# Attention and FFN schedule rework: earlier softmax rows, deferred weight centring, last bias folded into block 1, high/low residual split read in place, finer final output

A Trainium2 kernel in raw Bass for eight cores, reviewed for correctness before it was run.

## The reference

~~~python
import numpy as np
import jax
import jax.numpy as jnp
def _softmax(x, axis=-1):
    return jax.nn.softmax(x, axis=axis)
def _gelu(x):
    return jax.nn.gelu(x, approximate=True)
def _silu(x):
    return jax.nn.silu(x)
def _sigmoid(x):
    return jax.nn.sigmoid(x)
def _layernorm(x, axis=-1, eps=1e-5):
    m = jnp.mean(x, axis=axis, keepdims=True)
    v = jnp.var(x, axis=axis, keepdims=True)
    return (x - m) / jnp.sqrt(v + eps)
def _scatter_add(tgt, idx, src, axis=0):
    return tgt.at[idx].add(src)
def _segment_sum(src, seg, n):
    return jax.ops.segment_sum(src, seg, n)
kernel_name = 'mk_seq_postln_d1_jaxref_1024_00b8c5'
def setup_inputs(seed: int = 0):
    np.random.seed(seed)
    _w = jnp.asarray
    def _L0_attn_setup():
        import jax, jax.numpy as jnp
        import numpy as np
        import math
        E = 1024
        B, T = (8, 2048)
        key = jax.random.key(seed)
        ks = jax.random.split(key, 7)
        s = 1.0 / math.sqrt(E)
        return {'X': jax.random.normal(ks[0], (B, T, E), dtype=jnp.float32), 'Wq': jax.random.uniform(ks[1], (E, E), jnp.float32, -s, s), 'bq': jax.random.uniform(ks[2], (E,), jnp.float32, -s, s), 'Wk': jax.random.uniform(ks[3], (E, E), jnp.float32, -s, s), 'bk': jax.random.uniform(ks[4], (E,), jnp.float32, -s, s), 'Wv': jax.random.uniform(ks[5], (E, E), jnp.float32, -s, s), 'bv': jax.random.uniform(ks[6], (E,), jnp.float32, -s, s)}
    _L0_attn_in = _L0_attn_setup()
    def _L0_ffn_setup():
        import jax, jax.numpy as jnp
        import numpy as np
        GROUP = 16
        EPS = 1e-05
        def _dequant(q, scale):
            w = q.astype(jnp.float32) / 7.5 - 1.0
            return w * jnp.repeat(scale, GROUP, axis=1)
        def _qlora_linear(x, q, scale, bias, la, lb):
            w = _dequant(q, scale)
            base = jnp.einsum('btd,od->bto', x, w) + bias
            lora = jnp.einsum('btr,or->bto', jnp.einsum('btd,rd->btr', x, la), lb)
            return base + lora
        def _layernorm(x, g, b):
            mu = jnp.mean(x, axis=-1, keepdims=True)
            var = jnp.mean(jnp.square(x - mu), axis=-1, keepdims=True)
            return (x - mu) * jax.lax.rsqrt(var + EPS) * g + b
        key = jax.random.key(seed)
        ks = jax.random.split(key, 6)
        D, R, B, T = (1024, 32, 8, 4096)
        x = jax.random.normal(ks[0], (B, T, D), dtype=jnp.float32)
        qweights = jax.random.randint(ks[1], (6, D, D), 0, 16, dtype=jnp.int32)
        scales = jax.random.uniform(ks[2], (6, D, D // GROUP), dtype=jnp.float32)
        biases = jax.random.normal(ks[3], (6, D), dtype=jnp.float32) * 0.02
        lora_a = jax.random.normal(ks[4], (6, R, D), dtype=jnp.float32) * 0.02
        lora_b = jax.random.normal(ks[5], (6, D, R), dtype=jnp.float32) * 0.02
        ln_gamma = jnp.ones((3, D), dtype=jnp.float32)
        ln_beta = jnp.zeros((3, D), dtype=jnp.float32)
        return {'x': x, 'qweights': qweights, 'scales': scales, 'biases': biases, 'lora_a': lora_a, 'lora_b': lora_b, 'ln_gamma': ln_gamma, 'ln_beta': ln_beta}
    _L0_ffn_in = _L0_ffn_setup()
    _d = {
        "L0_attn_X": _L0_attn_in["X"],
        "L0_attn_Wq": _L0_attn_in["Wq"],
        "L0_attn_bq": _L0_attn_in["bq"],
        "L0_attn_Wk": _L0_attn_in["Wk"],
        "L0_attn_bk": _L0_attn_in["bk"],
        "L0_attn_Wv": _L0_attn_in["Wv"],
        "L0_attn_bv": _L0_attn_in["bv"],
        "L0_ffn_qweights": _L0_ffn_in["qweights"],
        "L0_ffn_scales": _L0_ffn_in["scales"],
        "L0_ffn_biases": _L0_ffn_in["biases"],
        "L0_ffn_lora_a": _L0_ffn_in["lora_a"],
        "L0_ffn_lora_b": _L0_ffn_in["lora_b"],
        "L0_ffn_ln_gamma": _L0_ffn_in["ln_gamma"],
        "L0_ffn_ln_beta": _L0_ffn_in["ln_beta"],
    }
    _x0 = _d["L0_attn_X"]
    _d["L0_attn_X"] = jax.random.normal(jax.random.fold_in(jax.random.key(seed), 1), (16, 2048, 1024), dtype=_x0.dtype)
    del _x0
    return _d
def reference(L0_attn_X, L0_attn_Wq, L0_attn_bq, L0_attn_Wk, L0_attn_bk, L0_attn_Wv, L0_attn_bv, L0_ffn_qweights, L0_ffn_scales, L0_ffn_biases, L0_ffn_lora_a, L0_ffn_lora_b, L0_ffn_ln_gamma, L0_ffn_ln_beta):
    def _L0_attn_ref(X, Wq, bq, Wk, bk, Wv, bv):
        import jax, jax.numpy as jnp
        import numpy as np
        import math
        E = 1024
        B, T = (8, 2048)
        q = jnp.einsum('bte,fe->btf', X, Wq) + bq
        k = jnp.einsum('bte,fe->btf', X, Wk) + bk
        v = jnp.einsum('bte,fe->btf', X, Wv) + bv
        scores = jnp.einsum('bie,bje->bij', q, k) / math.sqrt(E)
        i = jnp.arange(scores.shape[-2])[:, None]
        j = jnp.arange(scores.shape[-1])[None, :]
        scores = jnp.where(j > i, -jnp.inf, scores)
        attn = jax.nn.softmax(scores, axis=-2)
        return jnp.einsum('bij,bje->bie', attn, v)
    def _L0_ffn_ref(x, qweights, scales, biases, lora_a, lora_b, ln_gamma, ln_beta):
        import jax, jax.numpy as jnp
        import numpy as np
        GROUP = 16
        EPS = 1e-05
        def _dequant(q, scale):
            w = q.astype(jnp.float32) / 7.5 - 1.0
            return w * jnp.repeat(scale, GROUP, axis=1)
        def _qlora_linear(x, q, scale, bias, la, lb):
            w = _dequant(q, scale)
            base = jnp.einsum('btd,od->bto', x, w) + bias
            lora = jnp.einsum('btr,or->bto', jnp.einsum('btd,rd->btr', x, la), lb)
            return base + lora
        def _layernorm(x, g, b):
            mu = jnp.mean(x, axis=-1, keepdims=True)
            var = jnp.mean(jnp.square(x - mu), axis=-1, keepdims=True)
            return (x - mu) * jax.lax.rsqrt(var + EPS) * g + b
        h = x
        for blk in range(3):
            i0, i1 = (2 * blk, 2 * blk + 1)
            y = _qlora_linear(h, qweights[i0], scales[i0], biases[i0], lora_a[i0], lora_b[i0])
            y = _layernorm(y, ln_gamma[blk], ln_beta[blk])
            y = jax.nn.gelu(y, approximate=False)
            y = _qlora_linear(y, qweights[i1], scales[i1], biases[i1], lora_a[i1], lora_b[i1])
            h = y + h
        return h
    x = L0_attn_X
    x = _layernorm(x + _L0_attn_ref(x, L0_attn_Wq, L0_attn_bq, L0_attn_Wk, L0_attn_bk, L0_attn_Wv, L0_attn_bv), axis=-1)
    x = _layernorm(x + _L0_ffn_ref(x, L0_ffn_qweights, L0_ffn_scales, L0_ffn_biases, L0_ffn_lora_a, L0_ffn_lora_b, L0_ffn_ln_gamma, L0_ffn_ln_beta), axis=-1)
    return x
~~~

## The kernel before

This version passed the check below.

Parts that the change does not touch are left out, as marked.

~~~python
import numpy as np
import ml_dtypes
from contextlib import ExitStack
import concourse.bass as bass
import concourse.mybir as mybir
from concourse.bass_utils import run_bass_kernel_spmd
F32 = mybir.dt.float32
BF16 = mybir.dt.bfloat16
I32 = mybir.dt.int32
AF = mybir.ActivationFunctionType
ALU = mybir.AluOpType
AX = mybir.AxisListType
E = 1024
T = 2048
NSEQ = 2
EC = 8
TT = 512
EPS = 1e-5
NEG = -1.0e30
NBLK = 3
A_XT = 0
A_R0 = 8192
A_H = 10240
A_V = 18432
A_P2 = 26624
A_WV = 28928
A_BT = 33024
A_R = 37120
A_DQ = 43264
A_DO = 47360
A_BVC = 48384
A_MU = 49408
A_RS = 49920
A_SQ = 50432
A_LORA = 50944
POOL_N = 51968
F_H = (A_DQ, 2048, A_H, A_V)
F_HB = (0, 6144, A_H + 4096, A_V + 4096)
F_Y = (A_DO, A_R0, A_H + 6144, A_V + 6144)
F_W = (A_BT, A_WV)
F_RS = (A_P2, A_P2 + 512, A_LORA, A_LORA + 512)
F_SQ = A_P2 + 1024
F_XR = A_R
F_OUT = (A_R + 2048, A_R + 3072, A_R + 4096, A_R + 5120)
C_BQ, C_BK, C_FB, C_GAM, C_BET, C_ONE = 0, 8, 16, 64, 88, 112
C_N = 240
S_EPS = 0
S_U = 8
S_W = 16
S_FBC = 24
S_T = 72
S_CJ = 144
S_ROW = 160
S_DQ = 352
S_FIN = 360
S_N = 440
class Queue:
# ... lines 58 to 62 left out
    def _waits(self, after):
# ... lines 64 to 71 left out
        return todo
    def put(self, fn, *after, sig=True):
        todo = self._waits(after)
        if not sig:
# ... lines 76 to 79 left out
        return (self.sem, self.n)
    def dma(self, slot, out, in_, *after):
        todo = self._waits(after)
        slot.n += 16
        self.items.append((todo, lambda e: e.dma_start(out=out, in_=in_), slot.sem, 16))
        return (slot.sem, slot.n)
    def emit(self, e, last):
        for todo, fn, sem, by in self.items:
            for s, v in todo:
# ... lines 89 to 98 left out
def build_program():
    nc = bass.Bass("TRN2", target_bir_lowering=False)
    din = lambda n, s, d: nc.dram_tensor(n, s, d, kind="ExternalInput").ap()
# ... lines 102 to 112 left out
    out_h = nc.dram_tensor("out", [NSEQ, T, E], F32, kind="ExternalOutput").ap()
    x1s = nc.dram_tensor("x1s", [NSEQ, 4, 128, EC * TT], F32)
    weffs = nc.dram_tensor("weffs", [6, EC, 128, E], BF16)
    with ExitStack() as ctx:
        sbt = lambda n, s, d: ctx.enter_context(nc.sbuf_tensor(n, s, d))
        POOLT = sbt("POOLT", [128, POOL_N], F32)
        CF = sbt("CF", [128, C_N], F32)
        CB = sbt("CB", [128, 384], BF16)
        SM = sbt("SM", [128, S_N], F32)
        HL = sbt("HL", [128, 48], BF16)
        ps = [ctx.enter_context(nc.psum_tensor(f"ps{i}", [128, 512], F32))
# ... lines 124 to 136 left out
        def newsem():
            semn[0] += 1
            return ctx.enter_context(nc.semaphore(f"s{semn[0]}"))
# ... lines 140 to 150 left out
        pieces = []
        def after_groups(n, fn):
            due.append((groups[0] + n, fn))
            due.sort(key=lambda d: d[0])
# ... lines 155 to 165 left out
        def flush_due():
            while due:
                due.pop(0)[1]()
        def mm(out, lhsT, rhs, start, stop, *after, sig=False):
            return pe.put(lambda e: e.matmul(out, lhsT, rhs, start=start, stop=stop),
                          *after, sig=sig)
        def a_act(out, in_, func, *after, bias=0.0, scale=1.0, acc=None):
            return act.put(lambda e: e.activation(out, in_, func, bias=bias, scale=scale,
                                                  accum_out=acc), *after)
        def v_tt(out, a, b, op, *after):
            return dve.put(lambda e: e.tensor_tensor(out, a, b, op), *after)
        def v_ts(out, a, s1, s2, op0, op1, *after):
            return dve.put(lambda e: e.tensor_scalar(out, a, s1, s2, op0, op1), *after)
        def v_ts1(out, a, s1, op0, *after):
            return dve.put(lambda e: e.tensor_scalar(out, a, s1, None, op0), *after)
        def v_stt(out, a, s, b, op0, op1, *after, acc=None, rev=False):
            return dve.put(lambda e: e.scalar_tensor_tensor(
                out, a, s, b, op0, op1, accum_out=acc, reverse1=rev), *after)
# ... lines 184 to 186 left out
        WK = [b16v(A_R + o * 512, 1024) for o in range(EC)]
        WQ = [b16v(A_DQ + o * 512, 1024) for o in range(EC)]
        XT = [[b16v(A_XT + s * 2048 + c * 256, 512) for c in range(EC)] for s in range(4)]
# ... lines 190 to 200 left out
        for o in range(1, EC - 1):
            k_wq[1][o] = (s_q1.sem, s_q1.n)
        s_x = [slot() for _ in range(4)]
        def load_x(seq, ic, s, *after):
            return pool.dma(s_x[s], XT3[s], xsrc[seq][:, :, ic * TT:(ic + 1) * TT], *after)
        k_x = [load_x(0, ic, ic) for ic in range(4)]
        k_wv = [sp.dma(slot(), f32v(A_V + o * 1024, 1024), wv_t[o * 128:(o + 1) * 128, :],
                       k_x[1]) for o in range(EC)]
        k_bv = sp.dma(s_bv, f32v(A_BVC, 1024), bv_h, k_x[1])
        s_lora = slot()
        k_eps = dve.put(lambda e: e.memset(col(S_EPS), EPS))
        hlv = hl[:, 0:32].rearrange("p (w o t) -> p w o t", w=2, t=2)
        bqk = cf[:, C_BQ:C_BQ + 16].rearrange("p (w o) -> p w o", w=2)
        t1 = v_ts1(hlv[:, :, :, 0], bqk, 1.0, ALU.mult, k_cf)
        k_hl = v_tt(hlv[:, :, :, 1], bqk, hlv[:, :, :, 0], ALU.subtract, t1)
        t1 = dve.put(lambda e: e.scalar_tensor_tensor(
            sm[:, S_T:S_T + 8], cf[:, C_BQ:C_BQ + 8], 1.0, cf[:, C_BK:C_BK + 8],
            ALU.mult, ALU.mult, accum_out=col(S_T + 8)))
        b, fr = bank_take()
        mm(ps[b][:, 0:48], ones_f, cf[:, C_FB:C_FB + 48], True, True, k_cf, *fr)
        p1 = mm(ps[b][:, 48:49], ones_f, col(S_T + 8), True, True, t1, sig=True)
        t2 = dve.put(lambda e: e.tensor_reduce(
            sm[:, S_T + 16:S_T + 22], ps[b][:, 0:48].rearrange("p (w c) -> p w c", c=8),
            AX.X, ALU.add), p1)
        k_bqbk = v_ts1(col(S_T + 24), ps[b][:, 48:49], float(E), ALU.mult)
        bank_give(b, k_bqbk)
        k_fb = v_ts1(sm[:, S_FBC:S_FBC + 48], cf[:, C_FB:C_FB + 48], 1.0, ALU.mult)
        for w in (0, 2, 4):
            k_fb = v_ts1(sm[:, S_FBC + w * 8:S_FBC + w * 8 + 8], cf[:, C_FB + w * 8:C_FB + w * 8 + 8],
                         col(S_T + 16 + w), ALU.subtract, t2, k_fb)
        fbc = lambda w, c: col(S_FBC + w * 8 + c)
        gam = lambda n, c: cf[:, C_GAM + n * 8 + c:C_GAM + n * 8 + c + 1]
        bet = lambda n, c: cf[:, C_BET + n * 8 + c:C_BET + n * 8 + c + 1]
        BT = [b16v(A_BT + c * 512, 1024) for c in range(EC)]
        k_bt = [[None, None] for _ in range(EC)]
        for h in range(2):
            bk = [bank_take() for _ in range(EC)]
            for o in range(EC):
                for et in range(EC):
                    p = mm(ps[bk[et][0]][:], WK[o][:, et * 128:(et + 1) * 128],
                           WQ[o][:, h * 512:(h + 1) * 512], o == 0, o == EC - 1,
                           k_wk[o], k_wq[h][o], *(bk[et][1] if o == 0 else ()),
                           sig=o == EC - 1)
                    if o == EC - 1:
                        dst, src = BT[et][:, h * 512:(h + 1) * 512], ps[bk[et][0]][:]
                        if et % 2:
                            t = a_act(dst, src, AF.Copy, p)
                        else:
                            t = dve.put(lambda e, d=dst, s=src: e.tensor_copy(d, s), p)
                        k_bt[et][h] = t
                        bank_give(bk[et][0], t)
            groups[0] += EC
            units[0] += 64
        def small_vec(W, hoff):
            b, fr = bank_take()
            for t in range(EC):
                for o in range(EC):
                    p = mm(ps[b][:, 2 * t:2 * t + 2], W[o][:, t * 128:(t + 1) * 128],
                           hl[:, hoff + 2 * o:hoff + 2 * o + 2], o == 0, o == EC - 1,
                           k_hl, *fr, sig=(t == EC - 1 and o == EC - 1))
            return b, p
        bu, pu = small_vec(WQ, 16)
        t1 = dve.put(lambda e: e.tensor_reduce(
            sm[:, S_T + 32:S_T + 40], ps[bu][:, 0:16].rearrange("p (c t) -> p c t", t=2),
            AX.X, ALU.add), pu)
        bank_give(bu, t1)
        k_u = v_ts1(sm[:, S_U:S_U + 8], sm[:, S_T + 32:S_T + 40], 1.0 / 32, ALU.mult, t1)
        bw, pw = small_vec(WK, 0)
        t1 = dve.put(lambda e: e.tensor_reduce(
            sm[:, S_W:S_W + 8], ps[bw][:, 0:16].rearrange("p (c t) -> p c t", t=2),
            AX.X, ALU.add), pw)
        bank_give(bw, t1)
        k_w = dve.put(lambda e: e.tensor_copy(hl[:, 32:40], sm[:, S_W:S_W + 8]), t1)
        p_wqk = pw
        WV = [b16v(A_WV + c * 512, 1024) for c in range(EC)]
        k_wvc = []
        for c in range(EC):
            st = f32v(A_V + c * 1024, 1024)
            rs = col(S_ROW + c)
            t = a_act(st, st, AF.Copy, k_wv[c], acc=rs)
            t2 = v_ts1(col(S_ROW + 8 + c), rs, 1.0 / E, ALU.mult, t)
            k_wvc.append(v_ts1(WV[c], st, col(S_ROW + 8 + c), ALU.subtract, t2))
        BVC = f32v(A_BVC, 1024)
        def centre_bv(tok):
            t = a_act(BVC, BVC, AF.Copy, tok, acc=col(S_T + 26))
            t2 = v_ts1(col(S_T + 27), col(S_T + 26), 1.0 / E, ALU.mult, t)
            return v_ts1(BVC, BVC, col(S_T + 27), ALU.subtract, t2)
        k_bvc = centre_bv(k_bv)
        s_dq = [[slot(), slot()] for _ in range(2)]
        s_do = [slot(), slot()]
        dq_free = [(p_wqk,), (p_wqk,)]
        do_free = [None, None]
        dq_ld = [None, None]
        dq_ab = [None, None]
# ... lines 295 to 297 left out
        def load_lora(first, n):
            la = plb[:, 2 * A_LORA:2 * A_LORA + 1024]
            lb = plb[:, 2 * A_LORA + 1024:2 * A_LORA + 2048]
            pool.dma(s_lora, la[0:32 * n], la_h[first:first + n].rearrange("w r e -> (w r) e"),
                     lora_free[0])
            k_lora[0] = pool.dma(s_lora, lb[0:32 * n],
                                 lb_h[first:first + n].rearrange("w r e -> (w r) e"),
                                 lora_free[0])
        def dq_load(k):
            w, c, s = k // 8, k % 8, k % 2
            a = A_DQ + s * 2048
            k1 = sp.dma(s_dq[s][0], i32v(a, 1024), qw_t[w, c * 128:(c + 1) * 128, :], *dq_free[s])
            k2 = sp.dma(s_dq[s][1], f32v(a + 1024, 1024), sc_t[w, c * 128:(c + 1) * 128, :],
                        *dq_free[s])
            dq_ld[s] = (k1, k2)
        def dq_scale(k):
            s = k % 2
            a = A_DQ + s * 2048
            q = f32v(a, 1024)
            t = a_act(q, i32v(a, 1024), AF.Copy, dq_ld[s][0], bias=-1.0, scale=1.0 / 7.5)
            dq_ab[s] = pool.put(lambda e: e.tensor_tensor(q, q, f32v(a + 1024, 1024), ALU.mult),
                                t, dq_ld[s][1])
        def dq_finish(k):
# ... lines 321 to 360 left out
        V = [b16v(A_V + t * 512, 1024) for t in range(16)]
# ... lines 362 to 374 left out
        RS = f32v(A_RS, 512)
        SQ = [b16v(a, 512) for a in (A_SQ, A_SQ + 256, *(A_BVC + 256 * s for s in range(4)))]
        NSQ = len(SQ)
        RGA = (A_R0, A_R, A_R + 2048, A_R + 4096)
        RG = [f32v(a, 2048) for a in RGA]
        R = [[f32v(a + c * 512, 512) for c in range(4)] for a in RGA]
# ... lines 381 to 389 left out
        last_pv = [None]
        def h_chunk(seq, jc, xs):
            for ft in range(EC):
                b, fr = bank_take()
# ... lines 394 to 482 left out
        def z_row(row):
# ... lines 484 to 487 left out
            if nb > 1:
                t = dve.put(lambda e: e.reduce_sum(col(ro + 10), sm[:, ro + 6:ro + 6 + nb], AX.X), te)
                z = ro + 10
            t = dve.put(lambda e: e.reciprocal(col(ro + 11), col(z)), t)
            k_v[jt] = a_act(V[jt], V[jt], AF.Copy, t, k_v[jt], scale=col(ro + 11))
        def x_groups(k):
            return (2 * k) % 4, (2 * k + 1) % 4
        k_rl = {}
        def load_r(seq, ic):
            for h, g in enumerate(x_groups(4 * seq + ic)):
                k_rl[(seq, ic, h)] = sp.dma(
                    s_rl[g], RG[g].rearrange("p (c t) -> p c t", t=TT),
                    xsrc[seq][:, 4 * h:4 * h + 4, ic * TT:(ic + 1) * TT], rg_free[g])
        k_xm = {}
        def mean_x(seq, ic, xs):
            b, fr = bank_take()
            for c in range(EC):
                p = mm(ps[b][:], ones_b, XT[xs][c], c == 0, c == EC - 1, k_cb, k_x[ic],
                       *(fr if c == 0 else ()), sig=c == EC - 1)
            xt_read[xs] = p
            t = a_act(mu, ps[b][:], AF.Copy, p, *mu_free)
            bank_give(b, t)
            group_end(8)
            mb = bass.AP(POOLT, A_MU, [[POOL_N, 128], [0, 2], [1, 512]])
            mu_free.clear()
            def piece(h, g, i):
                r3 = RG[g][:, i * 1024:(i + 1) * 1024].rearrange("p (c t) -> p c t", t=TT)
                tok = pool.put(lambda e: e.tensor_tensor(r3, r3, mb, ALU.subtract),
                               t, k_rl[(seq, ic, h)])
                k_xm[(seq, ic, 2 * h + i)] = tok
                mu_free.append(tok)
            subs[:] = [lambda h=h, g=g, i=i: piece(h, g, i)
                       for h, g in enumerate(x_groups(4 * seq + ic)) for i in range(2)]
        subs = []
        def sub_piece():
            if subs:
                subs.pop(0)()
        def pv_chunk(seq, ic):
            k = 4 * seq + ic
            gs = x_groups(k)
            vb = [None]
            def var_mm(c, q, t):
                if c == 0:
                    vb[0], fr = bank_take()
                else:
                    fr = ()
                p = mm(ps[vb[0]][:], ones_b, SQ[q], c == 0, c == EC - 1, t, *fr, sig=True)
                sq_free[q] = p
                if c == EC - 1:
                    finish(p)
            def finish(p):
                while pieces:
                    pieces.pop(0)()
                t = a_act(RS, ps[vb[0]][:], AF.Ln, p, k_eps, *rs_free, bias=col(S_EPS))
                bank_give(vb[0], t)
                t = a_act(RS, RS, AF.Exp, t, scale=-0.5)
                rb = bass.AP(POOLT, A_RS, [[POOL_N, 128], [0, 2], [1, 512]])
                rs_free.clear()
                def piece(h, g, i):
                    r3 = RG[g][:, i * 1024:(i + 1) * 1024].rearrange("p (c t) -> p c t", t=TT)
                    ta = pool.put(lambda e: e.tensor_tensor(r3, r3, rb, ALU.mult), t, *k_r)
                    rs_free.append(ta)
                    if i == 1:
                        rg_free[g] = pool.dma(s_rs[g], x1s[seq, ic, :, h * 2048:(h + 1) * 2048],
                                              RG[g], ta)
                        k_x1[(seq, ic, h)] = rg_free[g]
                for h, g in enumerate(gs):
                    for i in range(2):
                        pieces.append(lambda h=h, g=g, i=i: piece(h, g, i))
            k_r = []
            for et in range(EC):
# ... lines 559 to 561 left out
                for jt in range(n):
                    lo = 128 * (jt - 4 * ic) if jt >= 4 * ic else 0
                    u += (512 - lo) / 512
                    p = mm(ps[b][:, lo:512], V[jt][:, et * 128:(et + 1) * 128], P(jt, ic, lo, 512),
                           jt == 0, jt == n - 1, k_v[jt], k_p[(jt, ic)],
                           *(fr if jt == 0 else ()), sig=jt == n - 1)
                last_pv[0] = p
                r = R[gs[et // 4]][et % 4]
                t = v_tt(r, ps[b][:], r, ALU.add, p, k_xm[(seq, ic, et // 2)])
                k_r.append(t)
                bank_give(b, t)
                q = sqn[0] % NSQ
                sqn[0] += 1
                ta = a_act(SQ[q], r, AF.Square, t, sq_free[q], k_v[15])
                after_groups(3, lambda c=et, q=q, ta=ta: var_mm(c, q, ta))
                if et == EC - 1:
                    k_r.append(ta)
                group_end(u)
                if et == 3 and 1 <= ic < 3:
                    while pieces:
                        pieces.pop(0)()
                    load_r(seq, ic + 1)
                if et == 7 and ic < 3:
                    for _ in range(4):
                        pieces.append(sub_piece)
        FH = [f32v(a, 4096) for a in F_H]
        FHs = [[f32v(F_H[t] + c * 512, 512) for c in range(EC)] for t in range(4)]
        FLO = [[b16v(F_H[t] + c * 512, 512) for c in range(EC)] for t in range(4)]
        FHB = [[b16v(F_HB[t] + c * 256, 512) for c in range(EC)] for t in range(4)]
        FY = [[b16v(F_Y[t] + c * 256, 512) for c in range(EC)] for t in range(4)]
        FW = [[b16v(F_W[s] + c * 512, 1024) for c in range(EC)] for s in range(2)]
        FRS = [f32v(a, 512) for a in F_RS]
        FSQ = [b16v(F_SQ + s * 256, 512) for s in range(5)]
        FXR = [f32v(F_XR + s * 512, 512) for s in range(4)]
        FOUT = [f32v(a, 1024) for a in F_OUT]
        s_fh = [slot() for _ in range(4)]
        s_fw = [[slot(), slot()] for _ in range(2)]
        s_xr = [slot() for _ in range(4)]
        s_out = [slot() for _ in range(4)]
        fh_free, fhb_free, fy_free = [()] * 4, [()] * 4, [()] * 4
        fw_free = [(), ()]
        k_fh, k_hb, k_fw = {}, {t: [None] * EC for t in range(4)}, {}
        def load_h(g, t):
            k_fh[t] = sp.dma(s_fh[t], FH[t], x1s[g, t], k_x1[(g, t, 0)], k_x1[(g, t, 1)],
                             *fh_free[t])
        def cast_h(t):
            for i in range(2):
                tok = dve.put(lambda e, i=i: e.tensor_copy(
                    b16v(F_HB[t] + i * 1024, 2048), f32v(F_H[t] + i * 2048, 2048)),
                    k_fh[t], *fhb_free[t])
                k_hb[t][4 * i:4 * i + 4] = [tok] * 4
        def cast_piece(t, i):
            tok = a_act(b16v(F_HB[t] + i * 512, 1024), f32v(F_H[t] + i * 1024, 1024), AF.Copy,
                        k_fh[t], *fhb_free[t])
            k_hb[t][2 * i:2 * i + 2] = [tok] * 2
        def load_w(w):
            s = w % 2
            ks = []
            for h in range(2):
                ks.append(sp.dma(s_fw[s][h],
                                 b16v(F_W[s] + h * 2048, 4096).rearrange("p (c o) -> p c o", o=E),
                                 weffs[w, 4 * h:4 * h + 4].rearrange("c p o -> p c o"),
                                 k_weff[w][6], k_weff[w][7], *fw_free[s]))
            k_fw[w] = [ks[c // 4] for c in range(EC)]
        def ffn_prefetch():
            assert not slots_bg
            fh_free[0] = dq_free[0] + dq_free[1]
            fh_free[1] = (xt_read[1], xt_read[2])
            fhb_free[0], fhb_free[1] = (xt_read[0],), (xt_read[3],)
            fw_free[0], fw_free[1] = (p_hlast[0],), (p_vlast[0],)
            load_h(0, 0)
            load_w(0)
            load_h(0, 1)
            load_w(1)
            after_groups(8, lambda: cast_h(0))
            after_groups(10, lambda: late_cast())
        def late_cast():
            fhb_free[1] = (xt_read[3],)
            cast_h(1)
        p_hlast, p_vlast = [None], [None]
# ... lines 642 to 646 left out
        for n in range(49):
            slots_bg.append((200 + 40.0 * n, lambda n=n: dq_slot(n)))
        for seq in range(NSEQ):
            sl = slots[seq]
            k_h = [[] for _ in range(4)]
            k_v = [None] * 16
            if seq == 0:
                for jc in range(4):
                    h_chunk(seq, jc, sl[jc])
                c_bias(seq, sl)
                load_r(0, 0)
                load_r(0, 1)
                for ic in range(4):
                    v_chunk(seq, ic, sl[ic])
            else:
                for ic in range(4):
                    h_chunk(seq, ic, sl[ic])
                    if ic == 0:
                        k_bvc = centre_bv(sp.dma(s_bv, BVC, bv_h, *sq_free))
                        load_r(1, 0)
                    if ic == 2:
                        while pieces:
                            pieces.pop(0)()
                        load_r(1, 1)
                    v_chunk(seq, ic, sl[ic])
                c_bias(seq, sl)
            k_x_next = [None] * 4
            prev = None
            mean_x(seq, 0, sl[0])
            for _ in range(4):
                pieces.append(sub_piece)
            for ic in range(4):
                if ic == 3 and seq == 1:
                    ffn_prefetch()
                for jt in (range(0, 5), range(5, 9), range(9, 13), range(13, 16))[ic]:
                    row = s_row(jt, sl)
                    if prev is not None:
                        z_row(prev)
                    prev = row
                    if seq == 0 and jt % 4 == 3:
                        k_x_next[jt // 4] = load_x(1, jt // 4, jt // 4, xt_read[jt // 4])
                if ic == 3:
                    z_row(prev)
                while subs:
                    sub_piece()
                if ic + 1 < 4:
                    mean_x(seq, ic + 1, sl[ic + 1])
                pv_chunk(seq, ic)
            if seq == 0:
                k_x = k_x_next
        p_att = last_pv[0]
        assert not slots_bg
        fh_free[2], fh_free[3] = (p_att,), (p_att,)
        fhb_free[2], fhb_free[3] = (p_att,), (p_att,)
        fy_free[0] = (do_free[0], do_free[1], p_att)
        fy_free[1] = (rg_free[0], p_att)
        fy_free[2], fy_free[3] = (p_att,), (p_att,)
        frs_free = [(p_att,)] * 4
        fsq_free = [p_att] * 5
        act_att = (act.sem, act.n)
        cnt = {"sq": 0, "rs": 0, "xr": 0, "out": 0}
        finals = []
        gel_q, gel_now, res_q = [], [], []
        credit = [0.0, 0.0]
        def pre(rate, res_rate):
            credit[0] = min(credit[0] + rate, 1.0)
            if gel_q and credit[0] >= 1.0:
                credit[0] -= 1.0
                gel_now.append(gel_q.pop(0)())
            credit[1] = min(credit[1] + res_rate, 1.0)
            if res_q and credit[1] >= 1.0:
                credit[1] -= 1.0
                gel_now.append(res_q.pop(0))
        def post():
            while gel_now:
                gel_now.pop(0)()
        def y1(t, n):
            w = 2 * n
            s = w % 2
            sb = [None]
            k_g[t] = [None] * EC
            def stat_mm(o, q, tok):
                if o == 0:
                    sb[0], fr = bank_take()
                else:
                    fr = ()
                p = mm(ps[sb[0]][:], ones_b, FSQ[q], o == 0, o == EC - 1, tok, *fr, sig=True)
                fsq_free[q] = p
                if o == EC - 1:
                    finish(p)
            def finish(p):
                i = cnt["rs"] % 4
                cnt["rs"] += 1
                assert frs_free[i] is not None
                tl = a_act(FRS[i], ps[sb[0]][:], AF.Ln, p, *frs_free[i], bias=col(S_EPS))
                bank_give(sb[0], tl)
                te = a_act(FRS[i], FRS[i], AF.Exp, tl, scale=-0.5)
                frs_free[i] = None
                def step(o):
                    tm = v_tt(FY[t][o], FY[t][o], FRS[i], ALU.mult, te)
                    if o == EC - 1:
                        frs_free[i] = (tm,)
                    def gelu():
                        k_g[t][o] = a_act(FY[t][o], FY[t][o], AF.Gelu, tm, bias=bet(n, o),
                                          scale=gam(n, o))
                    return gelu
                after_groups(1, lambda: gel_q.extend(
                    [lambda o=o: step(o) for o in range(EC)]))
            for o in range(EC):
                pre(0.625, 0.6)
                b, fr = bank_take()
                for c in range(EC):
                    p = mm(ps[b][:], FW[s][c][:, o * 128:(o + 1) * 128], FHB[t][c],
                           c == 0, c == EC - 1, k_fw[w][c], k_hb[t][c],
                           *(fr if c == 0 else ()), sig=c == EC - 1)
                late = sq_free if (cnt["sq"] == 4) else ()
                ty = a_act(FY[t][o], ps[b][:], AF.Identity, p, k_fb,
                           *(fy_free[t] if o == 0 else ()), *late, bias=fbc(w, o))
                bank_give(b, ty)
                q = cnt["sq"] % 5
                cnt["sq"] += 1
                tq = v_tt(FSQ[q], FY[t][o], FY[t][o], ALU.mult, ty, fsq_free[q])
                post()
                after_groups(3, lambda o=o, q=q, tq=tq: stat_mm(o, q, tq))
                group_end(8)
            fw_free[s] = (p,)
            fhb_free[t] = (p,)
        def gelus_of(t):
            while None in k_g[t]:
                if not gel_q and not gel_now:
                    due.pop(0)[1]()
                    continue
                if gel_q:
                    gel_now.append(gel_q.pop(0)())
                post()
        def y2(t, n, g):
            w = 2 * n + 1
            s = w % 2
            hb = [None] * EC
            gelus_of(t)
            for o in range(EC):
                pre(1.0, 0.0)
                b, fr = bank_take()
                for c in range(EC):
                    p = mm(ps[b][:], FW[s][c][:, o * 128:(o + 1) * 128], FY[t][c],
                           c == 0, c == EC - 1, k_fw[w][c], k_g[t][c],
                           *(fr if c == 0 else ()), sig=c == EC - 1)
                h = FHs[t][o]
                th = v_stt(h, ps[b][:], fbc(w, o), h, ALU.add, ALU.add, p, k_fh[t])
                bank_give(b, th)
                post()
                hb[o] = a_act(FHB[t][o], h, AF.Copy, th, *fhb_free[t])
                if n == 1:
                    q = cnt["xr"] % 4
                    cnt["xr"] += 1
                    kx = sp.dma(s_xr[q], FXR[q], x1s[g, t, :, o * 512:(o + 1) * 512],
                                *xr_free[q])
                    tr = pool.put(lambda e, h=h, q=q: e.tensor_tensor(h, h, FXR[q], ALU.add),
                                  kx, hb[o], th)
                    xr_free[q] = (tr,)
                    k_res[t][o] = tr
                group_end(8)
            k_hb[t] = hb
            fw_free[s] = (p,)
            fy_free[t] = (p,)
        def split_res(t):
            def step(o):
                r = FHs[t][o]
                ta = a_act(FHB[t][o], r, AF.Identity, k_res[t][o], *fhb_free[t], bias=fbc(5, o))
                k_hi[t][o] = ta
                k_lo[t][o] = v_stt(FLO[t][o], r, fbc(5, o), FHB[t][o], ALU.add, ALU.subtract, ta)
            res_q.extend([lambda o=o: step(o) for o in range(EC)])
        def y3(t, g):
            gelus_of(t)
            while None in k_lo[t]:
                res_q.pop(0)()
            for pair in range(2):
                i = cnt["out"] % 2
                cnt["out"] += 1
                fo = S_FIN + 40 * i
                bks, tb = [], []
                for k2 in range(4):
                    ts, h = 2 * pair + k2 // 2, k2 % 2
                    tsl = slice(ts * 128, (ts + 1) * 128)
                    pre(1.0, 0.6)
                    b, fr = bank_take()
                    for c in range(EC):
                        mm(ps[b][:], FY[t][c][:, tsl], FW[1][c][:, h * 512:(h + 1) * 512],
                           c == 0, False, k_fw[5][c], k_g[t][c], *(fr if c == 0 else ()))
                    for k in range(4):
                        c = 4 * h + k
                        o = ps[b][:, k * 128:(k + 1) * 128]
                        mm(o, FHB[t][c][:, tsl], eye_b, False, False, k_hi[t][c])
                        p = mm(o, FLO[t][c][:, tsl], eye_b, False, k == 3, k_lo[t][c], sig=k == 3)
                    bks.append(b)
                    tb.append(dve.put(lambda e, b=b, k2=k2, fo=fo: e.bn_stats(
                        sm[:, fo + 6 * k2:fo + 6 * k2 + 6], ps[b][:]), p, *fin_free[i]))
                    post()
                    if k2 % 2:
                        j = k2 // 2
                        tb.append(dve.put(lambda e, fo=fo, j=j: e.bn_aggr(
                            sm[:, fo + 24 + 2 * j:fo + 26 + 2 * j],
                            sm[:, fo + 12 * j:fo + 12 * j + 12]), *tb))
                    group_end(10)
                two = lambda a: sm[:, fo + a:fo + a + 2]
                mv = sm[:, fo + 24:fo + 28].rearrange("p (t v) -> p t v", v=2)
                mean, var = mv[:, :, 0], mv[:, :, 1]
                ve, y, a, c2, nm = (two(x) for x in (28, 30, 32, 34, 36))
                t1 = v_ts1(ve, var, EPS, ALU.add, *tb)
                yi, vi = smi[:, fo + 30:fo + 32], smi[:, fo + 28:fo + 30]
                t1 = v_ts1(yi, vi, 1, ALU.logical_shift_right, t1)
                t1 = v_ts(yi, yi, -1, 0x5f3759df, ALU.mult, ALU.add, t1)
                for _ in range(3):
                    t1 = v_stt(a, y, -0.5, y, ALU.mult, ALU.mult, t1)
                    t1 = v_tt(c2, a, ve, ALU.mult, t1)
                    t1 = v_stt(y, c2, 1.5, y, ALU.add, ALU.mult, t1)
                t1 = v_stt(nm, mean, -1.0, y, ALU.mult, ALU.mult, t1)
                fin_free[i] = []
                for j in range(2):
                    q = (2 * cnt["out"] + j) % 4
                    for h in range(2):
                        b = bks[2 * j + h]
                        ta = a_act(FOUT[q][:, h * 512:(h + 1) * 512], ps[b][:], AF.Identity, t1,
                                   *fout_free[q], bias=col(fo + 36 + j), scale=col(fo + 30 + j))
                        bank_give(b, ta)
                    fin_free[i].append(ta)
                    row0 = t * TT + (2 * pair + j) * 128
                    k_out = pool.dma(s_out[q], out_h[g, row0:row0 + 128, :], FOUT[q], ta)
                    fout_free[q] = (k_out,)
                    finals.append(k_out)
            fw_free[1] = (p,)
            fy_free[t] = (p,)
            fhb_free[t] = (p,)
            fh_free[t] = (p,)
        k_g = {}
        fin_free = [[], []]
        xr_free = [(rg_free[1],)] * 4
        fout_free = [(rg_free[2],), (rg_free[2],), (rg_free[3],), (rg_free[3],)]
        for g in range(NSEQ):
            for n in range(NBLK):
                k_res = {t: [None] * EC for t in range(4)} if n == 1 else (k_res if n else {})
                k_hi = {t: [None] * EC for t in range(4)}
                k_lo = {t: [None] * EC for t in range(4)}
                for t in range(4):
                    if g == 0 and n == 0:
                        if t == 0:
                            load_h(0, 2)
                            load_h(0, 3)
                        if t in (1, 2):
                            cast_h(t + 1)
                    y1(t, n)
                    if n == 0 and g == 0 and t == 0:
                        while pieces:
                            pieces.pop(0)()
                        xr_free = [(rg_free[1],)] * 4
                        fout_free = [(rg_free[2],), (rg_free[2],), (rg_free[3],), (rg_free[3],)]
                    if n == 2:
                        split_res(t)
# ... lines 905 to 908 left out
                for t in range(4):
                    if n < 2:
                        y2(t, n, g)
                    else:
                        y3(t, g)
                        if g == 0:
                            load_h(1, t)
                            for i in range(4):
                                after_groups(4 + i, lambda t=t, i=i: cast_piece(t, i))
                if n < 2:
                    load_w(2 * n + 3)
# ... lines 920 to 940 left out
_CACHE = {}
# ... lines 942 to 965 left out
def kernel(**inputs):
    X = np.ascontiguousarray(np.asarray(inputs["L0_attn_X"], dtype=np.float32))
# ... lines 968 to 979 left out
~~~

## The change

The change shortens stalls across the fused attention and FFN kernel. Centring of the value weights moves behind the first projections, all score rows are issued before the last two PV chunks, and residual loads and mean subtraction are re-timed with per-chunk work lists. The last FFN bias is folded into block 1's bias and subtracted again for the next block's bf16 input. The final residual is then split by reading the high halves of the fp32 words as bf16 and storing only the remainder. The very last token tile is normalised in smaller units, shared by ScalarE and VectorE, with half-row output DMAs.

~~~diff
--- before.py
+++ after.py
@@ -227,8 +227,11 @@
         k_fb = v_ts1(sm[:, S_FBC:S_FBC + 48], cf[:, C_FB:C_FB + 48], 1.0, ALU.mult)
         for w in (0, 2, 4):
             k_fb = v_ts1(sm[:, S_FBC + w * 8:S_FBC + w * 8 + 8], cf[:, C_FB + w * 8:C_FB + w * 8 + 8],
                          col(S_T + 16 + w), ALU.subtract, t2, k_fb)
+        k_fb = v_tt(sm[:, S_FBC + 24:S_FBC + 32], sm[:, S_FBC + 24:S_FBC + 32],
+                    cf[:, C_FB + 40:C_FB + 48], ALU.add, k_fb)
+        k_fb = v_ts1(sm[:, S_T + 56:S_T + 64], cf[:, C_FB + 40:C_FB + 48], -1.0, ALU.mult, k_fb)
         fbc = lambda w, c: col(S_FBC + w * 8 + c)
         gam = lambda n, c: cf[:, C_GAM + n * 8 + c:C_GAM + n * 8 + c + 1]
         bet = lambda n, c: cf[:, C_BET + n * 8 + c:C_BET + n * 8 + c + 1]
         BT = [b16v(A_BT + c * 512, 1024) for c in range(EC)]
@@ -273,20 +276,20 @@
         k_w = dve.put(lambda e: e.tensor_copy(hl[:, 32:40], sm[:, S_W:S_W + 8]), t1)
         p_wqk = pw
         WV = [b16v(A_WV + c * 512, 1024) for c in range(EC)]
         k_wvc = []
-        for c in range(EC):
-            st = f32v(A_V + c * 1024, 1024)
-            rs = col(S_ROW + c)
-            t = a_act(st, st, AF.Copy, k_wv[c], acc=rs)
-            t2 = v_ts1(col(S_ROW + 8 + c), rs, 1.0 / E, ALU.mult, t)
-            k_wvc.append(v_ts1(WV[c], st, col(S_ROW + 8 + c), ALU.subtract, t2))
         BVC = f32v(A_BVC, 1024)
+        def centre_wv():
+            for c in range(EC):
+                st = f32v(A_V + c * 1024, 1024)
+                rs = col(S_ROW + c)
+                t = a_act(st, st, AF.Copy, k_wv[c], acc=rs)
+                t2 = v_ts1(col(S_ROW + 8 + c), rs, 1.0 / E, ALU.mult, t)
+                k_wvc.append(v_ts1(WV[c], st, col(S_ROW + 8 + c), ALU.subtract, t2))
         def centre_bv(tok):
             t = a_act(BVC, BVC, AF.Copy, tok, acc=col(S_T + 26))
             t2 = v_ts1(col(S_T + 27), col(S_T + 26), 1.0 / E, ALU.mult, t)
             return v_ts1(BVC, BVC, col(S_T + 27), ALU.subtract, t2)
-        k_bvc = centre_bv(k_bv)
         s_dq = [[slot(), slot()] for _ in range(2)]
         s_do = [slot(), slot()]
         dq_free = [(p_wqk,), (p_wqk,)]
         do_free = [None, None]
@@ -515,14 +518,14 @@
                 tok = pool.put(lambda e: e.tensor_tensor(r3, r3, mb, ALU.subtract),
                                t, k_rl[(seq, ic, h)])
                 k_xm[(seq, ic, 2 * h + i)] = tok
                 mu_free.append(tok)
-            subs[:] = [lambda h=h, g=g, i=i: piece(h, g, i)
+            subs[(seq, ic)] = [lambda h=h, g=g, i=i: piece(h, g, i)
                        for h, g in enumerate(x_groups(4 * seq + ic)) for i in range(2)]
-        subs = []
-        def sub_piece():
-            if subs:
-                subs.pop(0)()
+        subs = {}
+        def sub_piece(k):
+            if subs[k]:
+                subs[k].pop(0)()
         def pv_chunk(seq, ic):
             k = 4 * seq + ic
             gs = x_groups(k)
             vb = [None]
@@ -576,18 +579,19 @@
                 after_groups(3, lambda c=et, q=q, ta=ta: var_mm(c, q, ta))
                 if et == EC - 1:
                     k_r.append(ta)
                 group_end(u)
-                if et == 3 and 1 <= ic < 3:
+                if (ic, et) in ((1, 7), (2, 5)):
                     while pieces:
                         pieces.pop(0)()
                     load_r(seq, ic + 1)
                 if et == 7 and ic < 3:
-                    for _ in range(4):
-                        pieces.append(sub_piece)
+                    after_groups(1 if ic == 0 else 3, lambda: pieces.extend(
+                        [lambda: sub_piece((seq, ic + 1))] * 4))
         FH = [f32v(a, 4096) for a in F_H]
         FHs = [[f32v(F_H[t] + c * 512, 512) for c in range(EC)] for t in range(4)]
-        FLO = [[b16v(F_H[t] + c * 512, 512) for c in range(EC)] for t in range(4)]
+        FHI = [[b16v(F_H[t] + c * 512, 1024).rearrange("p (k w) -> p k w", w=2)[:, :, 1]
+                for c in range(EC)] for t in range(4)]
         FHB = [[b16v(F_HB[t] + c * 256, 512) for c in range(EC)] for t in range(4)]
         FY = [[b16v(F_Y[t] + c * 256, 512) for c in range(EC)] for t in range(4)]
         FW = [[b16v(F_W[s] + c * 512, 1024) for c in range(EC)] for s in range(2)]
         FRS = [f32v(a, 512) for a in F_RS]
@@ -597,8 +601,9 @@
         s_fh = [slot() for _ in range(4)]
         s_fw = [[slot(), slot()] for _ in range(2)]
         s_xr = [slot() for _ in range(4)]
         s_out = [slot() for _ in range(4)]
+        s_tail = [slot(), slot()]
         fh_free, fhb_free, fy_free = [()] * 4, [()] * 4, [()] * 4
         fw_free = [(), ()]
         k_fh, k_hb, k_fw = {}, {t: [None] * EC for t in range(4)}, {}
         def load_h(g, t):
@@ -623,9 +628,10 @@
                                  weffs[w, 4 * h:4 * h + 4].rearrange("c p o -> p c o"),
                                  k_weff[w][6], k_weff[w][7], *fw_free[s]))
             k_fw[w] = [ks[c // 4] for c in range(EC)]
         def ffn_prefetch():
-            assert not slots_bg
+            while slots_bg:
+                slots_bg.pop(0)[1]()
             fh_free[0] = dq_free[0] + dq_free[1]
             fh_free[1] = (xt_read[1], xt_read[2])
             fhb_free[0], fhb_free[1] = (xt_read[0],), (xt_read[3],)
             fw_free[0], fw_free[1] = (p_hlast[0],), (p_vlast[0],)
@@ -652,8 +658,11 @@
             k_v = [None] * 16
             if seq == 0:
                 for jc in range(4):
                     h_chunk(seq, jc, sl[jc])
+                    if jc == 2:
+                        centre_wv()
+                k_bvc = centre_bv(k_bv)
                 c_bias(seq, sl)
                 load_r(0, 0)
                 load_r(0, 1)
                 for ic in range(4):
@@ -673,25 +682,27 @@
             k_x_next = [None] * 4
             prev = None
             mean_x(seq, 0, sl[0])
             for _ in range(4):
-                pieces.append(sub_piece)
+                pieces.append(lambda k=(seq, 0): sub_piece(k))
             for ic in range(4):
                 if ic == 3 and seq == 1:
                     ffn_prefetch()
-                for jt in (range(0, 5), range(5, 9), range(9, 13), range(13, 16))[ic]:
+                for jt in (range(0, 6), range(6, 10), range(10, 16), ())[ic]:
                     row = s_row(jt, sl)
                     if prev is not None:
                         z_row(prev)
                     prev = row
-                    if seq == 0 and jt % 4 == 3:
+                    if seq == 0 and jt in (3, 7, 11):
                         k_x_next[jt // 4] = load_x(1, jt // 4, jt // 4, xt_read[jt // 4])
-                if ic == 3:
+                if ic == 2:
                     z_row(prev)
-                while subs:
-                    sub_piece()
+                while subs[(seq, ic)]:
+                    sub_piece((seq, ic))
                 if ic + 1 < 4:
                     mean_x(seq, ic + 1, sl[ic + 1])
+                    if seq == 0 and ic == 2:
+                        k_x_next[3] = load_x(1, 3, 3, xt_read[3])
                 pv_chunk(seq, ic)
             if seq == 0:
                 k_x = k_x_next
         p_att = last_pv[0]
@@ -703,21 +714,21 @@
         fy_free[2], fy_free[3] = (p_att,), (p_att,)
         frs_free = [(p_att,)] * 4
         fsq_free = [p_att] * 5
         act_att = (act.sem, act.n)
-        cnt = {"sq": 0, "rs": 0, "xr": 0, "out": 0}
+        cnt = {"sq": 0, "rs": 0, "xr": 0, "out": 0, "fo": 0}
         finals = []
         gel_q, gel_now, res_q = [], [], []
         credit = [0.0, 0.0]
         def pre(rate, res_rate):
-            credit[0] = min(credit[0] + rate, 1.0)
+            credit[0] = min(credit[0] + rate, 1.75)
             if gel_q and credit[0] >= 1.0:
                 credit[0] -= 1.0
                 gel_now.append(gel_q.pop(0)())
-            credit[1] = min(credit[1] + res_rate, 1.0)
+            credit[1] = min(credit[1] + res_rate, 1.75)
             if res_q and credit[1] >= 1.0:
                 credit[1] -= 1.0
-                gel_now.append(res_q.pop(0))
+                res_q.pop(0)()
         def post():
             while gel_now:
                 gel_now.pop(0)()
         def y1(t, n):
@@ -752,9 +763,9 @@
                     return gelu
                 after_groups(1, lambda: gel_q.extend(
                     [lambda o=o: step(o) for o in range(EC)]))
             for o in range(EC):
-                pre(0.625, 0.6)
+                pre(0.75, 0.75)
                 b, fr = bank_take()
                 for c in range(EC):
                     p = mm(ps[b][:], FW[s][c][:, o * 128:(o + 1) * 128], FHB[t][c],
                            c == 0, c == EC - 1, k_fw[w][c], k_hb[t][c],
@@ -794,9 +805,13 @@
                 h = FHs[t][o]
                 th = v_stt(h, ps[b][:], fbc(w, o), h, ALU.add, ALU.add, p, k_fh[t])
                 bank_give(b, th)
                 post()
-                hb[o] = a_act(FHB[t][o], h, AF.Copy, th, *fhb_free[t])
+                if n == 1:
+                    hb[o] = a_act(FHB[t][o], h, AF.Identity, th, *fhb_free[t],
+                                  bias=col(S_T + 56 + o))
+                else:
+                    hb[o] = a_act(FHB[t][o], h, AF.Copy, th, *fhb_free[t])
                 if n == 1:
                     q = cnt["xr"] % 4
                     cnt["xr"] += 1
                     kx = sp.dma(s_xr[q], FXR[q], x1s[g, t, :, o * 512:(o + 1) * 512],
@@ -810,35 +825,35 @@
             fw_free[s] = (p,)
             fy_free[t] = (p,)
         def split_res(t):
             def step(o):
-                r = FHs[t][o]
-                ta = a_act(FHB[t][o], r, AF.Identity, k_res[t][o], *fhb_free[t], bias=fbc(5, o))
-                k_hi[t][o] = ta
-                k_lo[t][o] = v_stt(FLO[t][o], r, fbc(5, o), FHB[t][o], ALU.add, ALU.subtract, ta)
+                k_lo[t][o] = v_tt(FHB[t][o], FHs[t][o], FHI[t][o], ALU.subtract, k_res[t][o],
+                                  *fhb_free[t])
             res_q.extend([lambda o=o: step(o) for o in range(EC)])
         def y3(t, g):
             gelus_of(t)
             while None in k_lo[t]:
                 res_q.pop(0)()
-            for pair in range(2):
+            last = g == NSEQ - 1 and t == 3
+            for pair in ([0, 1], [2], [3]) if last else ([0, 1], [2, 3]):
                 i = cnt["out"] % 2
+                np_ = len(pair)
                 cnt["out"] += 1
                 fo = S_FIN + 40 * i
                 bks, tb = [], []
-                for k2 in range(4):
-                    ts, h = 2 * pair + k2 // 2, k2 % 2
+                for k2 in range(2 * np_):
+                    ts, h = pair[k2 // 2], k2 % 2
                     tsl = slice(ts * 128, (ts + 1) * 128)
-                    pre(1.0, 0.6)
+                    pre(1.0, 1.0)
                     b, fr = bank_take()
                     for c in range(EC):
                         mm(ps[b][:], FY[t][c][:, tsl], FW[1][c][:, h * 512:(h + 1) * 512],
                            c == 0, False, k_fw[5][c], k_g[t][c], *(fr if c == 0 else ()))
                     for k in range(4):
                         c = 4 * h + k
                         o = ps[b][:, k * 128:(k + 1) * 128]
-                        mm(o, FHB[t][c][:, tsl], eye_b, False, False, k_hi[t][c])
-                        p = mm(o, FLO[t][c][:, tsl], eye_b, False, k == 3, k_lo[t][c], sig=k == 3)
+                        mm(o, FHI[t][c][:, tsl], eye_b, False, False, k_res[t][c])
+                        p = mm(o, FHB[t][c][:, tsl], eye_b, False, k == 3, k_lo[t][c], sig=k == 3)
                     bks.append(b)
                     tb.append(dve.put(lambda e, b=b, k2=k2, fo=fo: e.bn_stats(
                         sm[:, fo + 6 * k2:fo + 6 * k2 + 6], ps[b][:]), p, *fin_free[i]))
                     post()
@@ -847,34 +862,44 @@
                         tb.append(dve.put(lambda e, fo=fo, j=j: e.bn_aggr(
                             sm[:, fo + 24 + 2 * j:fo + 26 + 2 * j],
                             sm[:, fo + 12 * j:fo + 12 * j + 12]), *tb))
                     group_end(10)
-                two = lambda a: sm[:, fo + a:fo + a + 2]
-                mv = sm[:, fo + 24:fo + 28].rearrange("p (t v) -> p t v", v=2)
+                two = lambda a: sm[:, fo + a:fo + a + np_]
+                mv = sm[:, fo + 24:fo + 24 + 2 * np_].rearrange("p (t v) -> p t v", v=2)
                 mean, var = mv[:, :, 0], mv[:, :, 1]
                 ve, y, a, c2, nm = (two(x) for x in (28, 30, 32, 34, 36))
                 t1 = v_ts1(ve, var, EPS, ALU.add, *tb)
-                yi, vi = smi[:, fo + 30:fo + 32], smi[:, fo + 28:fo + 30]
+                yi, vi = smi[:, fo + 30:fo + 30 + np_], smi[:, fo + 28:fo + 28 + np_]
                 t1 = v_ts1(yi, vi, 1, ALU.logical_shift_right, t1)
                 t1 = v_ts(yi, yi, -1, 0x5f3759df, ALU.mult, ALU.add, t1)
                 for _ in range(3):
                     t1 = v_stt(a, y, -0.5, y, ALU.mult, ALU.mult, t1)
                     t1 = v_tt(c2, a, ve, ALU.mult, t1)
                     t1 = v_stt(y, c2, 1.5, y, ALU.add, ALU.mult, t1)
                 t1 = v_stt(nm, mean, -1.0, y, ALU.mult, ALU.mult, t1)
                 fin_free[i] = []
-                for j in range(2):
-                    q = (2 * cnt["out"] + j) % 4
+                for j in range(np_):
+                    q = cnt["fo"] % 4
+                    cnt["fo"] += 1
+                    row0 = t * TT + pair[j] * 128
+                    out = out_h[g, row0:row0 + 128, :]
                     for h in range(2):
                         b = bks[2 * j + h]
-                        ta = a_act(FOUT[q][:, h * 512:(h + 1) * 512], ps[b][:], AF.Identity, t1,
-                                   *fout_free[q], bias=col(fo + 36 + j), scale=col(fo + 30 + j))
+                        hs = slice(h * 512, (h + 1) * 512)
+                        if last and h == 1:
+                            ta = v_ts(FOUT[q][:, hs], ps[b][:], col(fo + 30 + j),
+                                      col(fo + 36 + j), ALU.mult, ALU.add, t1, *fout_free[q])
+                        else:
+                            ta = a_act(FOUT[q][:, hs], ps[b][:], AF.Identity, t1, *fout_free[q],
+                                       bias=col(fo + 36 + j), scale=col(fo + 30 + j))
                         bank_give(b, ta)
-                    fin_free[i].append(ta)
-                    row0 = t * TT + (2 * pair + j) * 128
-                    k_out = pool.dma(s_out[q], out_h[g, row0:row0 + 128, :], FOUT[q], ta)
-                    fout_free[q] = (k_out,)
-                    finals.append(k_out)
+                        fin_free[i].append(ta)
+                        if last:
+                            finals.append(sp.dma(s_tail[h], out[:, hs], FOUT[q][:, hs], ta))
+                    if not last:
+                        k_out = pool.dma(s_out[q], out, FOUT[q], ta)
+                        fout_free[q] = (k_out,)
+                        finals.append(k_out)
             fw_free[1] = (p,)
             fy_free[t] = (p,)
             fhb_free[t] = (p,)
             fh_free[t] = (p,)
@@ -884,9 +909,8 @@
         fout_free = [(rg_free[2],), (rg_free[2],), (rg_free[3],), (rg_free[3],)]
         for g in range(NSEQ):
             for n in range(NBLK):
                 k_res = {t: [None] * EC for t in range(4)} if n == 1 else (k_res if n else {})
-                k_hi = {t: [None] * EC for t in range(4)}
                 k_lo = {t: [None] * EC for t in range(4)}
                 for t in range(4):
                     if g == 0 and n == 0:
                         if t == 0:
~~~

## The check

The check is the build for the chip, then a run in the instruction-level simulator with its race detector on. The run must end, and the outputs must be finite and agree with the reference within bounds. The ways it can end:

A. it passes
B. a data race: two accesses to the same memory (SBUF, PSUM or DRAM) that nothing orders, a PSUM bank conflict among them
C. a semaphore race: a wait that different increments can meet, or an increment or clear that is not ordered with a wait and can change what the wait sees
D. deadlock or hang: instructions wait on each other for ever, whether the build finds the cycle, the simulator stops, or the run times out
E. NaN or inf turns up in an output or on the way
F. wrong values: finite, but they differ from the reference by more than the check allows
G. a read of memory that was never written or still holds another tile's data, or an access out of bounds
H. the build refuses the kernel: no space, an operand or instruction that the hardware rules do not allow, or a check of the builder such as low-precision accumulation
I. the chip stops the program with an error

## The review, before the run

**Bias fold.** `S_FBC + 24` is w=3 and `C_FB + 40` is w=5. `y2` at n=1 therefore makes h + b5, and `bias=col(S_T + 56 + o)` removes b5 for FHB. The Pool add of FXR leaves x1 + h + b5, so b5 counts once. The new DVE writes chain on `k_fb`. ACT waits for `k_fb` in `y1` before any read. Columns 128–135 sit below `S_CJ` = 144, and no visible code uses them.

**Residual split.** `FHI` is element 1 of each bf16 pair, the high half on a little-endian layout. It is a step-2 operand that moves no partition. The remainder is at most about 2^-7 relative, and bf16 keeps about 2^-16 overall.
- FHB is overwritten only after `*fhb_free[t]`, the last matmul of `y1(t,2)`.
- The matmuls wait on `k_res` (Pool) and `k_lo` (DVE).
- `fh_free[t] = (p,)` also covers the DVE reads of FHs, because p waits on every `k_lo[t][c]`.
- Mixed fp32/bf16 `tensor_tensor` already occurs in `hlv`.

**Row order.**
- `pv_chunk(0)` needs rows 0–3 scaled; z has reached row 4.
- Chunk 1 needs 0–7; z has reached 8.
- Chunks 2 and 3 follow `z_row(15)`, issued at `ic == 2`. The empty range at ic=3 issues no second one.
- `load_x(1,3,3,...)` moves after `mean_x(0,3)`, whose p follows row 15 on PE.

**RG groups.**
- `load_r(seq,2)` at (1,7) reuses groups 0 and 1. Chunk 0's `finish` ran during the rows between, and the flush sets `rg_free`.
- `load_r(seq,3)` at (2,5) reuses groups 2 and 3 after chunk 1 in the same way.
- `subs` is keyed by chunk, so a leftover `sub_piece` finds an empty list. The lambdas bind `pv_chunk`'s own arguments.
- All subs are emitted before the next `mean_x`, so `mu_free` is complete. `finish` flushes before it uses `rs_free`.

**PV 2 to PV 3 with no rows between.**
- Chunk 2's `finish` now lands at et=1 of chunk 3. SQ has six buffers with a lag of about three, so reuse is covered.
- `fy_free[1] = (rg_free[0], p_att)` needs two of chunk 2's pieces popped in the remaining six groups. One piece per group is enough.
- In sequence 1, `load_r(1,0)` follows `h_chunk(1,0)`, whose second group runs chunk (0,3)'s `finish` and its flush.

**Prefetch.** `ffn_prefetch` is now followed by exactly eight group ends, where it was about eleven. `after_groups(8, cast_h(0))` fires at the last one if the omitted `group_end` compares with `<=`. A strict comparison would leave `k_hb[0]` None at the first `y1`. `late_cast` lands in `y1(0,0)`, before `y1(1,0)`.

**centre_wv.** `k_wvc` is filled before `v_chunk`, whose accumulation waits for all eight entries. The staging area A_V is untouched by H.

**Final tail.**
- `cnt["fo"]` is 28 on entry, so q = 0..3 are each used once, guarded by `fout_free`.
- `fin_free` holds both the ACT and the DVE readers, which matters when the third unit reuses `fo`.
- Width-1 slices are consistent, and banks drop to two in the units `[2]` and `[3]`.
- DVE computes x·rstd + nm, as ACT does.

**Least trusted: `s_tail[h]`.** Four DMAs share each semaphore with nothing ordering one after another. The Trainium skill's DMA page warns that intermediate counts are then ambiguous. Here only `finals` waits, so a per-semaphore maximum of 64 needs all four to complete. A separate wait for 16 would be ambiguous. Existing code waits on totals (`s_lora`, `s_q1.n`), and instructions are given many tokens of one semaphore (`*k_r`), which suggests that waits are reduced to maxima.

**Deadlock.** Every wait names an instruction emitted earlier, so no cycle can form.

Chances: A 81%, B 6%, C 5%, D 1%, E 1%, F 3%, G 1%, H 2%, I 0%.

Forecast: A

## The result

The version failed with a semaphore race.

~~~text
SemaphoreRace: Pool (I-1263) waits for semaphore $170 s71 >= 16, which can be met by SP (I-424) (incremented it to 16) and also by SP (I-428) (incremented it to 32): on hardware the wait may pass after either.
~~~

## The repair

A later version passed the same check. Against the failing version:

~~~diff
--- before.py
+++ after.py
@@ -596,19 +596,18 @@
         FW = [[b16v(F_W[s] + c * 512, 1024) for c in range(EC)] for s in range(2)]
         FRS = [f32v(a, 512) for a in F_RS]
         FSQ = [b16v(F_SQ + s * 256, 512) for s in range(5)]
         FXR = [f32v(F_XR + s * 512, 512) for s in range(4)]
         FOUT = [f32v(a, 1024) for a in F_OUT]
         s_fh = [slot() for _ in range(4)]
         s_fw = [[slot(), slot()] for _ in range(2)]
         s_xr = [slot() for _ in range(4)]
         s_out = [slot() for _ in range(4)]
-        s_tail = [slot(), slot()]
         fh_free, fhb_free, fy_free = [()] * 4, [()] * 4, [()] * 4
         fw_free = [(), ()]
         k_fh, k_hb, k_fw = {}, {t: [None] * EC for t in range(4)}, {}
         def load_h(g, t):
             k_fh[t] = sp.dma(s_fh[t], FH[t], x1s[g, t], k_x1[(g, t, 0)], k_x1[(g, t, 1)],
                              *fh_free[t])
         def cast_h(t):
             for i in range(2):
                 tok = dve.put(lambda e, i=i: e.tensor_copy(
@@ -888,19 +887,19 @@
                         if last and h == 1:
                             ta = v_ts(FOUT[q][:, hs], ps[b][:], col(fo + 30 + j),
                                       col(fo + 36 + j), ALU.mult, ALU.add, t1, *fout_free[q])
                         else:
                             ta = a_act(FOUT[q][:, hs], ps[b][:], AF.Identity, t1, *fout_free[q],
                                        bias=col(fo + 36 + j), scale=col(fo + 30 + j))
                         bank_give(b, ta)
                         fin_free[i].append(ta)
                         if last:
-                            finals.append(sp.dma(s_tail[h], out[:, hs], FOUT[q][:, hs], ta))
+                            finals.append(sp.dma(slot(), out[:, hs], FOUT[q][:, hs], ta))
                     if not last:
                         k_out = pool.dma(s_out[q], out, FOUT[q], ta)
                         fout_free[q] = (k_out,)
                         finals.append(k_out)
             fw_free[1] = (p,)
             fy_free[t] = (p,)
             fhb_free[t] = (p,)
             fh_free[t] = (p,)
         k_g = {}
~~~

## Which parts matter

Each of these was run through the same check:

- only the part of the repair at lines 897 to 897 (from `finals.append(sp.dma(s_tail[h], out[:, hs], FOUT[q][:, hs], ta))`) of the failing version: passed the check

## Why

**The fault.** The last tile sends its output in half rows, and all the half rows of one column half share one semaphore:

`finals.append(sp.dma(s_tail[h], out[:, hs], FOUT[q][:, hs], ta))`

With `last` true, the units are `[0, 1]`, `[2]` and `[3]`. That makes four trips of `j`, each with `h` = 0 and 1, so eight DMAs in all and four on each `s_tail[h]`. `Queue.dma` does `slot.n += 16` and returns `(slot.sem, slot.n)`. `finals` therefore collects the targets 16, 32, 48 and 64 for each of the two semaphores.

**What orders these DMAs.** Each waits for its own `ta`, the write into `FOUT[q]`. That write waits for `t1` and `*fout_free[q]`. In the last tile q runs 0, 1, 2, 3, so each `fout_free[q]` holds an older transfer on `s_out[q]`, never one on `s_tail`. In the `last` branch `fout_free` is not updated either. No tail DMA waits for an earlier tail DMA to complete. SP issues them in order, but issue order does not order their completion.

**The message.** Pool waits for `s71 >= 16`. SP I-424 takes the semaphore to 16 and I-428 takes it to 32. By those values they are the first two DMAs on one `s_tail[h]`, which are `j` = 0 and `j` = 1 of unit `[0, 1]`. Both can be in flight together, so either can supply the increments that satisfy the wait. A wait for 16 does not say which transfer has landed.

**Why the other slots are different.**
- For `s_out[q]`, the next user of slot q runs after an ACT write that waits on `fout_free[q] = (k_out,)`. The next increment is ordered behind a wait for the previous one.
- `s_lora` carries two DMAs with no wait between them, but only the second token is kept, in `k_lora[0]`. The intermediate count is never waited for there.
- `s_tail` had neither protection: its increments were unordered and every intermediate token was kept.

**The repair.** The line becomes `sp.dma(slot(), ...)`, which gives each of the eight DMAs its own semaphore. Each wait for 16 then has one DMA that can meet it. This cures the fault, because the ambiguity no longer exists. That line alone passed the check, so it is the whole cure. Deleting `s_tail = [slot(), slot()]` removes two slots that are no longer used. The cost is eight semaphores in place of two.

A smaller change in semaphores would keep `s_tail` and put only the last token of each, 64, into `finals`. The existing use of `s_lora` suggests this would be accepted. It was not run.

**Not settled.** The code that consumes `finals` and the body of `_waits` are left out. The message proves that a wait for 16 is emitted on Pool, but not whether waits for 32, 48 and 64 follow. Nor does it say which of the two `s_tail` slots is `s71`. The single-line repair establishes that `s71` is one of them.

## On a chip

On its own the wait for 16 is unsound on a chip: the Trainium skill's page "DMA: Bandwidth & Descriptors" says that a later DMA's early engine completions can fill an earlier DMA's count on a shared semaphore. If the kernel also waits for 64, all four transfers on that semaphore must have landed, because 64 is the sum of their increments, and their part of the output would still be complete. Whether that last wait is emitted is not shown, so real harm is undecided.

## The review in hindsight

The review found the place and the mechanism. It named `s_tail[h]` as least trusted, said that four unordered DMAs share each semaphore, and wrote "A separate wait for 16 would be ambiguous." It still gave C 5% and forecast A.

The step that went wrong is "Existing code waits on totals (`s_lora`, `s_q1.n`), and instructions are given many tokens of one semaphore (`*k_r`), which suggests that waits are reduced to maxima." Those examples do not support it. `load_lora` keeps only the second DMA's token and `s_q1.n` is the total when it is read, so neither shows an intermediate count of unordered DMAs reaching a wait. `k_r` holds compute-engine tokens rather than DMA completions.

`_waits` is left out, so its reduction could not be read and the review is not at fault there. What could be read is that `dma` returns `(slot.sem, slot.n)` at each call and that the new line appends every one, including 16 and 32. Setting that beside `fout_free[q] = (k_out,)`, which orders reuse of `s_out[q]`, would have shown the new line to be the odd one out. The safety argument rested on unseen code and deserved far less confidence.

## What to carry to other kernels

When a change gives several DMAs one semaphore, list every count that is waited for and ask whether each DMA is ordered behind the completion of the one before. If it is not, no count that covers only some of the unordered DMAs may be waited for; a semaphore per in-flight DMA passed the check here. Issue order on one queue is not completion order. Existing shared semaphores are a precedent only if their waits use the same kind of count.
